# Transformer block with adjacency-masked attention, layer norms and a GELU MLP

A Trainium2 kernel in raw Bass, and a series of changes to it. Each change is traced through the code, then its result is given.

The kernel runs groups of two batch entries through a software pipeline: iteration `j` handles LN1, the Q, K and V projections and the first four score steps of group `j`, the rest of attention up to the first MLP layer of group `j - 1`, and the second MLP layer of group `j - 2`. Each engine runs its own `body(j)`, unrolled at both ends and inside `engine.Fori` in between. The projection, score and MLP products use hi and lo parts of their operands, and PSUM is divided into three shared dense banks, two score banks, two transpose banks and `pv_bank`. The table `DENSE_BANK` assigns units to banks, and `plan.uses` turns that order into the counts that `filled` and `read` must reach. All other ordering between the engines and the DMA queue comes from named semaphores with explicit counts.

## The inputs

The reference program's inputs, by name, type and shape:

~~~text
x: float32 [32, 256, 256]
adj: bool [32, 256, 256]
L0_gnn_ln1_g: float32 [256]
L0_gnn_ln1_b: float32 [256]
L0_gnn_ln2_g: float32 [256]
L0_gnn_ln2_b: float32 [256]
L0_gnn_Wq: float32 [256, 256]
L0_gnn_bq: float32 [256]
L0_gnn_Wk: float32 [256, 256]
L0_gnn_bk: float32 [256]
L0_gnn_Wv: float32 [256, 256]
L0_gnn_bv: float32 [256]
L0_gnn_Wo: float32 [256, 256]
L0_gnn_bo: float32 [256]
L0_gnn_W1: float32 [256, 1024]
L0_gnn_b1: float32 [1024]
L0_gnn_W2: float32 [1024, 256]
L0_gnn_b2: float32 [256]
~~~

## The kernel

This version passes the check below.

~~~python
from contextlib import ExitStack
import concourse.bass as bass
from concourse import mybir
ALU = mybir.AluOpType
ACT = mybir.ActivationFunctionType
AX = mybir.AxisListType
F32 = mybir.dt.float32
F32R = mybir.dt.float32r
U8 = mybir.dt.uint8
P = 128
HEADS = 8
LN_EPS = 1e-5
MASKED = 1e30
HUGE = 3e38
DENSE_BANK = {
    "W2_0": 1, "W2_1": 2, "RT0": 0, "LN1T0": 1, "RT1": 0, "LN1T1": 1, "RT2": 0, "QK0": 1, "QK1": 2, "RT3": 0,
    "Wo0": 1, "QK2": 0, "Wo1": 2, "QK3": 1, "V0": 0, "LN2T0": 2, "LN2T1": 0, "V1": 1,
    "W1_0": 2, "W1_1": 0, "W1_2": 1, "W1_3": 2, "W1_4": 0, "W1_5": 1, "W1_6": 2, "W1_7": 0,
}
DENSE_BANKS = 3
COPIED_BY_ACT = (0, 2, 5, 7, 9, 12, 15)
STEPS = 16
MLP_UNITS = (4, 4, 2, 2, 2, 2, 2, 1, 2, 2, 2, 1, 2, 1, 2, 1)
class Plan:
    def __init__(self, groups):
        self.groups = groups
        self.looped = (3, groups - 1)
    def has(self, j, back):
        return not isinstance(j, int) or 0 <= j - back < self.groups
    def units(self, j):
        def there(name):
            if name.startswith("W2"):
                return self.has(j, 2)
            if name[:2] in ("RT", "Wo", "W1") or name.startswith("LN2"):
                return self.has(j, 1)
            return self.has(j, 0)
        return [n for n in DENSE_BANK if there(n)]
    def bank(self, name):
        return DENSE_BANK[name]
    def uses(self, j, name, back=0):
        bank = self.bank(name)
        def in_iteration(k):
            return sum(self.bank(n) == bank for n in self.units(k))
        def before(k):
            return sum(in_iteration(i) for i in range(k))
        first = self.looped[0]
        units = self.units(j - back if isinstance(j, int) else first)
        here = sum(self.bank(n) == bank for n in units[: units.index(name) + 1])
        if isinstance(j, int):
            return before(j - back) + here
        each = in_iteration(first)
        return j * each + (before(first) + here - each * (first + back))
def wait(engine, semaphore, count):
    if isinstance(count, int) and count <= 0:
        return
    engine.wait_ge(semaphore, count)
def copied(step, by_act):
    return sum((s in COPIED_BY_ACT) == by_act for s in range(step + 1))
def gnn_block(nc, x, adj, columns, bo_row, b2_row, wq, wk, wv, wo, w1, w2, out):
    B, S, H = x.shape
    FF = w1.shape[1]
    HD = H // HEADS
    KC = H // P
    FC = FF // P
    GB = 2
    G = B // GB
    QT = S // P
    TOK = GB * S
    TILES = TOK // P
    QUADS = GB * KC
    assert (KC, FC, QT, HD, STEPS) == (2, 8, 2, 32, GB * HEADS)
    plan = Plan(G)
    SCALE = float(HD) ** -0.5
    STACK_DMAS = 2 * 4
    x_dram = x.rearrange("b (t p) h -> p (b t) h", p=P)
    out_dram = out.rearrange("b (t p) h -> p (b t) h", p=P)
    adj_dram = adj.rearrange("b (t p) k -> p (b t) k", p=P)
    with ExitStack() as ctx:
        def sb(name, shape, dt=F32):
            return ctx.enter_context(nc.sbuf_tensor(name, shape, dt))
        def psum(name):
            return ctx.enter_context(nc.psum_tensor(name, [P, 512], F32))
        def sem(name):
            return ctx.enter_context(nc.semaphore(name))
        split = {}
        for name, chunks, width in (("wq", KC, H), ("wk", KC, H), ("wv", KC, H), ("wo", KC, H),
                                    ("w1", KC, FF), ("w2", FC, H)):
            split[name] = (sb(f"{name}_hi", [P, chunks, width], F32R), sb(f"{name}_lo", [P, chunks, width], F32R))
        cols = sb("cols", [P, columns.shape[1]])
        qk_bias = sb("qk_bias", [P, 4])
        bv_col = sb("bv_col", [P, KC])
        b1_col = sb("b1_col", [P, FC])
        bo_all = sb("bo_all", [P, H])
        b2_all = sb("b2_all", [P, H])
        ident = sb("ident", [P, P])
        neg_half = sb("neg_half", [P, TILES])
        norm1 = sb("norm1", [P, TILES, H])
        norm1_hi = sb("norm1_hi", [P, KC, TOK], F32R)
        norm1_lo = sb("norm1_lo", [P, KC, TOK], F32R)
        proj = sb("proj", [P, KC, 4, TOK], F32R)
        stack = sb("stack", [P, 2, HEADS, TOK], F32R)
        v_nat = sb("v_nat", [P, GB, QT, H])
        adj_u8 = sb("adj_u8", [P, TILES, S], U8)
        mask_add = sb("mask_add", [P, TILES, S])
        neg_max = sb("neg_max", [P, STEPS, QT])
        row_sum = sb("row_sum", [P, STEPS, QT])
        row_inv = sb("row_inv", [P, 4, QT])
        inv_wide = sb("inv_wide", [P, QT, 4, HD])
        probs = sb("probs", [P, 4, QT, S])
        probs_t = sb("probs_t", [P, 8, 512])
        inv_t = sb("inv_t", [P, 2, S])
        attn = sb("attn", [P, 2, S])
        attn_hi = sb("attn_hi", [P, KC, TOK], F32R)
        attn_lo = sb("attn_lo", [P, KC, TOK], F32R)
        norm2_hi, norm2_lo = attn_hi, attn_lo
        x_mid = sb("x_mid", [P, TILES, H])
        norm2 = sb("norm2", [P, TILES, H])
        result = sb("result", [P, TILES, H])
        hidden = sb("hidden", [P, 2, TOK])
        hid_hi = sb("hid_hi", [P, FC, TOK], F32R)
        hid_lo = sb("hid_lo", [P, FC, TOK], F32R)
        stats1 = sb("stats1", [P, TILES, 6])
        stats2 = sb("stats2", [P, TILES, 6])
        moments1 = sb("moments1", [P, TILES, 2])
        moments2 = sb("moments2", [P, TILES, 2])
        var1 = sb("var1", [P, TILES])
        var2 = sb("var2", [P, TILES])
        rstd1 = sb("rstd1", [P, TILES])
        rstd2 = sb("rstd2", [P, TILES])
        raw = {
            "wq": probs[:, 0].rearrange("p a b -> p (a b)").rearrange("p (c n) -> p c n", c=KC),
            "wk": probs[:, 1].rearrange("p a b -> p (a b)").rearrange("p (c n) -> p c n", c=KC),
            "wv": probs[:, 2].rearrange("p a b -> p (a b)").rearrange("p (c n) -> p c n", c=KC),
            "wo": probs[:, 3].rearrange("p a b -> p (a b)").rearrange("p (c n) -> p c n", c=KC),
            "w1": probs_t[:, 0:4].rearrange("p a b -> p (a b)").rearrange("p (c n) -> p c n", c=KC),
            "w2": probs_t[:, 4:8].rearrange("p a b -> p (a b)").rearrange("p (c n) -> p c n", c=FC),
        }
        G1, BE1, G2, BE2, BQ, BK, BV, B1 = 0, 2, 4, 6, 8, 10, 12, 14
        score_bank = [psum(f"score_bank{i}") for i in range(2)]
        pt_bank = [psum(f"pt_bank{i}") for i in range(2)]
        pv_bank = psum("pv_bank")
        dense = [psum(f"dense{i}") for i in range(DENSE_BANKS)]
        consts_in = sem("consts_in")
        passed = sem("passed")
        w_in = {name: sem(f"{name}_in") for name in split}
        ident_ready, half_ready = sem("ident_ready"), sem("half_ready")
        bias_mm, biases_ready, bv_ready, bv_spread = (
            sem("bias_mm"), sem("biases_ready"), sem("bv_ready"), sem("bv_spread"))
        hi_by_dve, hi_by_act, weights_split = sem("hi_by_dve"), sem("hi_by_act"), sem("weights_split")
        x_ln1_in, x_mid_in, adj_in = sem("x_ln1_in"), sem("x_mid_in"), sem("adj_in")
        stats1_step, moments1_ready, var1_ready, rstd1_ready = (
            sem("stats1_step"), sem("moments1_ready"), sem("var1_ready"), sem("rstd1_ready"))
        stats2_step, moments2_ready, var2_ready, rstd2_ready = (
            sem("stats2_step"), sem("moments2_ready"), sem("var2_ready"), sem("rstd2_ready"))
        norm1_ready, norm2_ready = sem("norm1_ready"), sem("norm2_ready")
        norm1_hi_ready, norm2_hi_ready = sem("norm1_hi_ready"), sem("norm2_hi_ready")
        proj_hi_ready = sem("proj_hi_ready")
        stacked = [sem(f"stacked{pair}") for pair in range(HEADS // 2)]
        mask_ready = sem("mask_ready")
        scores_ready, max_ready, probs_ready = sem("scores_ready"), sem("max_ready"), sem("probs_ready")
        pt_filled, pt_by_act, pt_by_dve = sem("pt_filled"), sem("pt_by_act"), sem("pt_by_dve")
        inv_ready, wide_ready = sem("inv_ready"), sem("wide_ready")
        pv_done, attn_ready, attn_hi_ready, attn_lo_by_pool, attn_lo_by_dve = (
            sem("pv_done"), sem("attn_ready"), sem("attn_hi_ready"), sem("attn_lo_by_pool"), sem("attn_lo_by_dve"))
        x_biased, result_seeded = sem("x_biased"), sem("result_seeded")
        hid_hi_ready, hid_lo_by_pool, hid_lo_by_dve = (
            sem("hid_hi_ready"), sem("hid_lo_by_pool"), sem("hid_lo_by_dve"))
        stored = sem("stored")
        filled = [sem(f"filled{i}") for i in range(DENSE_BANKS)]
        read = [sem(f"read{i}") for i in range(DENSE_BANKS)]
        def run(engine, body):
            lo, hi = plan.looped
            for j in range(lo):
                body(j)
            with engine.Fori(lo, hi) as j:
                body(j)
            for j in range(hi, G + 2):
                body(j)
        def carried(engine):
            engine.sem_inc(passed, 1)
        def wait_filled(engine, j, unit, back=0):
            wait(engine, filled[plan.bank(unit)], plan.uses(j, unit, back))
        def wait_free(engine, j, unit):
            wait(engine, read[plan.bank(unit)], plan.uses(j, unit) - 1)
        def wait_read(engine, j, unit, back=0):
            wait(engine, read[plan.bank(unit)], plan.uses(j, unit, back))
        def bank_of(unit):
            return dense[plan.bank(unit)]
        def chunks_of(unit):
            return bank_of(unit)[:].rearrange("p (k s) -> p k s", k=KC)
        def hid_lo_count(group, f):
            ready = (hid_lo_by_pool, hid_lo_by_dve)[f % 2]
            return ready, FC // 2 * group + f // 2 + 1
        block = ctx.enter_context(nc.Block())
        @block.sync
        def _(sp):
            sp.dma_start(cols[:], columns).then_inc(consts_in, 16)
            sp.dma_start(bo_all[:], bo_row.partition_broadcast(P)).then_inc(consts_in, 16)
            sp.dma_start(b2_all[:], b2_row.partition_broadcast(P)).then_inc(consts_in, 16)
            sp.dma_start(norm1[:], x_dram[:, 0:TILES]).then_inc(x_ln1_in, 16)
            for name, w in (("wq", wq), ("wk", wk), ("wv", wv), ("wo", wo), ("w1", w1), ("w2", w2)):
                sp.dma_start(raw[name], w.rearrange("(c p) n -> p c n", p=P)).then_inc(w_in[name], 16)
            def body(j):
                if plan.has(j, 1):
                    wait(sp, norm2_ready, TILES * (j - 1))
                    carried(sp)
                    wait(sp, result_seeded, j - 1)
                    carried(sp)
                    sp.dma_start(x_mid[:], x_dram[:, bass.ds((j - 1) * TILES, TILES)]).then_inc(x_mid_in, 16)
                if plan.has(j, 0):
                    wait(sp, mask_ready, j)
                    carried(sp)
                    sp.dma_start(adj_u8[:], adj_dram[:, bass.ds(j * TILES, TILES)]).then_inc(adj_in, 16)
                if plan.has(j, 2):
                    for u in range(GB):
                        wait_read(sp, j, f"W2_{u}")
                        carried(sp)
                        sp.dma_start(out_dram[:, bass.ds((j - 2) * TILES + QT * u, QT)],
                                     result[:, QT * u:QT * u + QT]).then_inc(stored, 16)
                if plan.has(j, -1):
                    wait_filled(sp, j, "LN1T1")
                    carried(sp)
                    sp.dma_start(norm1[:], x_dram[:, bass.ds((j + 1) * TILES, TILES)]).then_inc(x_ln1_in, 16)
                if plan.has(j, 0):
                    wait(sp, scores_ready, STEPS * j)
                    carried(sp)
                    for c in range(KC):
                        wait_read(sp, j, f"QK{2 * c}")
                        carried(sp)
                        wait_read(sp, j, f"QK{2 * c + 1}")
                        carried(sp)
                        for g in range(4):
                            for r, parts in enumerate((slice(0, 3, 2), slice(0, 4, 3), slice(1, 3, 1), slice(1, 4, 2))):
                                sp.dma_start(stack[HD * r:HD * r + HD, :, 4 * c + g].bitcast(F32),
                                             proj[HD * g:HD * g + HD, c, parts].bitcast(F32)
                                             ).then_inc(stacked[2 * c + g // 2], 16)
            run(sp, body)
            sp.wait_ge(stored, 16 * GB * G)
        @block.tensor
        def _(pe):
            def beta_products(bank, names, beta):
                column = 0
                for name in names:
                    pe.wait_ge(w_in[name], 16)
                    for m in range(split[name][0].shape[2] // P):
                        for k in range(KC):
                            last = pe.matmul(bank[:, column:column + 1], raw[name][:, k, P * m:P * m + P],
                                             cols[:, beta + k:beta + k + 1], start=(k == 0), stop=(k == KC - 1))
                        column += 1
                last.then_inc(bias_mm, 1)
            pe.wait_ge(consts_in, 16 * 3)
            beta_products(pv_bank, ("wq", "wk", "wv"), BE1)
            pe.wait_ge(ident_ready, 2)
            def three(bank, lhs, rhs, chunks, release=None):
                n = 0
                for c in range(chunks):
                    for a, b in ((0, 0), (0, 1), (1, 0)):
                        last = pe.matmul(bank, lhs(a, c), rhs(b, c), start=(n == 0), stop=(n == 3 * chunks - 1))
                        n += 1
                if release is not None:
                    last.then_inc(release, 1)
            ln1 = (norm1_hi, norm1_lo)
            ln2 = (norm2_hi, norm2_lo)
            att = (attn_hi, attn_lo)
            hid = (hid_hi, hid_lo)
            def scores(a, t):
                b, h = t // HEADS, t % HEADS
                if t in (0, 2, 4, 6):
                    wait(pe, stacked[t // 2], 16 * STACK_DMAS * (a + 1))
                wait(pe, max_ready, 2 * (STEPS * a + t - 1))
                for q in range(QT):
                    last = pe.matmul(score_bank[t % 2][:, S * q:S * q + S],
                                     stack[:, 0, h, S * b + P * q:S * b + P * q + P],
                                     stack[:, 1, h, S * b:S * b + S], start=True, stop=True)
                last.then_inc(scores_ready, 1)
            def turn(j, t):
                a = j - 1
                wait(pe, probs_ready, 2 * (STEPS * a + t + 1))
                before, turns = (t - 2, a) if t >= 2 else (t - 2 + STEPS, a - 1)
                if before in COPIED_BY_ACT:
                    wait(pe, pt_by_act, turns * copied(STEPS - 1, True) + copied(before, True))
                else:
                    wait(pe, pt_by_dve, turns * copied(STEPS - 1, False) + copied(before, False))
                for k in range(QT):
                    for q in range(QT):
                        last = pe.transpose(pt_bank[t % 2][:, S * k + P * q:S * k + P * q + P],
                                            probs[:, t % 4, q, P * k:P * k + P], ident[:])
                last.then_inc(pt_filled, 1)
            def values(j, quad):
                a, b, c = j - 1, quad // KC, quad % KC
                if quad == 0:
                    wait_read(pe, j, "V0", back=1)
                    wait_read(pe, j, "V1", back=1)
                last_step = 4 * quad + 3
                wait(pe, pt_by_act, a * copied(STEPS - 1, True) + copied(last_step, True))
                wait(pe, pt_by_dve, a * copied(STEPS - 1, False) + copied(last_step, False))
                wait(pe, attn_ready, QUADS * a + quad)
                for k in range(QT):
                    for g in range(4):
                        h = 4 * c + g
                        last = pe.matmul(pv_bank[HD * g:HD * g + HD, S * (quad % 2):S * (quad % 2) + S],
                                         v_nat[:, b, k, HD * h:HD * h + HD],
                                         probs_t[:, (4 * quad + g) % 8, S * k:S * k + S],
                                         start=(k == 0), stop=(k == QT - 1))
                last.then_inc(pv_done, 1)
            def turn_inverse(j, quad):
                unit = f"RT{quad}"
                wait(pe, wide_ready, QUADS * (j - 1) + quad + 1)
                wait_free(pe, j, unit)
                for q in range(QT):
                    last = pe.transpose(bank_of(unit)[:, P * q:P * q + P],
                                        inv_wide[:, q].rearrange("p g d -> p (g d)"), ident[:])
                last.then_inc(filled[plan.bank(unit)], 1)
            def mlp_out(j, n):
                half, piece, u = n // (2 * FC), n // 2 % FC, n % 2
                unit, tile = f"W2_{half}", QT * half + u
                if piece == 0 and u == 0:
                    wait_free(pe, j, unit)
                if half == 0 and u == 0:
                    lo_ready, count = hid_lo_count(j - 2, piece)
                    wait(pe, hid_hi_ready, FC * (j - 2) + piece + 1)
                    wait(pe, lo_ready, count)
                for i, (a, b) in enumerate(((0, 0), (0, 1), (1, 0))):
                    last = pe.matmul(bank_of(unit)[:, H * u:H * u + H], hid[a][:, piece, P * tile:P * tile + P],
                                     split["w2"][b][:, piece, :], start=(piece == 0 and u == 0 and i == 0),
                                     stop=(piece == FC - 1 and i == 2), skip_group_check=True)
                if piece == FC - 1 and u == QT - 1:
                    last.then_inc(filled[plan.bank(unit)], 1)
            def turn_norm1(j, k):
                unit = f"LN1T{k}"
                wait_free(pe, j, unit)
                wait(pe, norm1_ready, TILES * (j + 1))
                for t in range(TILES):
                    last = pe.transpose(bank_of(unit)[:, P * t:P * t + P], norm1[:, t, P * k:P * k + P], ident[:])
                last.then_inc(filled[plan.bank(unit)], 1)
            def turn_norm2(j, b):
                unit = f"LN2T{b}"
                wait_free(pe, j, unit)
                for t in range(QT * b, QT * b + QT):
                    wait(pe, norm2_ready, TILES * (j - 1) + t + 1)
                    for k in range(KC):
                        last = pe.transpose(bank_of(unit)[:, S * k + P * (t % QT):S * k + P * (t % QT) + P],
                                            norm2[:, t, P * k:P * k + P], ident[:])
                last.then_inc(filled[plan.bank(unit)], 1)
            def project(j, m):
                unit, w = f"QK{m}", split["wk" if m % 2 else "wq"]
                if m == 0:
                    wait_read(pe, j, "LN1T0")
                    wait_read(pe, j, "LN1T1")
                wait_free(pe, j, unit)
                c = m // 2
                three(bank_of(unit)[:], lambda a, k: w[a][:, k, P * c:P * c + P], lambda b, k: ln1[b][:, k, :],
                      KC, filled[plan.bank(unit)])
            def project_v(j, b, tiles=range(QT)):
                unit = f"V{b}"
                if 0 in tiles:
                    wait_free(pe, j, unit)
                for t in tiles:
                    tile = QT * b + t
                    three(bank_of(unit)[:, H * t:H * t + H], lambda a, k: ln1[a][:, k, P * tile:P * tile + P],
                          lambda c, k: split["wv"][c][:, k, :], KC, filled[plan.bank(unit)] if t == QT - 1 else None)
            def project_out(j, b):
                unit = f"Wo{b}"
                done = QUADS * (j - 1) + KC * (b + 1)
                wait(pe, attn_hi_ready, done)
                wait(pe, (attn_lo_by_pool, attn_lo_by_dve)[b], KC * j)
                wait_free(pe, j, unit)
                for t in range(QT):
                    tile = QT * b + t
                    three(bank_of(unit)[:, H * t:H * t + H], lambda a, k: att[a][:, k, P * tile:P * tile + P],
                          lambda c, k: split["wo"][c][:, k, :], KC, filled[plan.bank(unit)] if t == QT - 1 else None)
            def mlp_in(j, f):
                unit, w = f"W1_{f}", split["w1"]
                if f == 0:
                    wait(pe, norm2_hi_ready, GB * j)
                wait_free(pe, j, unit)
                for n, (a, b, k) in enumerate([(a, 0, k) for k in range(KC) for a in (0, 1)] +
                                              [(0, 1, k) for k in range(KC)]):
                    if f == 0 and n == 2 * KC:
                        wait_read(pe, j, "LN2T0")
                        wait_read(pe, j, "LN2T1")
                    last = pe.matmul(bank_of(unit)[:], w[a][:, k, P * f:P * f + P], ln2[b][:, k, :],
                                     start=(n == 0), stop=(n == 3 * KC - 1))
                last.then_inc(filled[plan.bank(unit)], 1)
            def body(j):
                now, before, two_before = plan.has(j, 0), plan.has(j, 1), plan.has(j, 2)
                if isinstance(j, int) and j == 0:
                    beta_products(pt_bank[0], ("w1",), BE2)
                    pe.wait_ge(w_in["wo"], 16)
                    pe.wait_ge(bv_spread, 1)
                    for k in range(KC):
                        last = pe.matmul(pt_bank[1][:, 0:H], inv_t[:, 0, P * k:P * k + P], raw["wo"][:, k, :],
                                         start=(k == 0), stop=(k == KC - 1))
                    last.then_inc(bias_mm, 1)
                    pe.wait_ge(weights_split, 3)
                if isinstance(j, int) and j == 1:
                    pe.wait_ge(biases_ready, 3)
                    pe.wait_ge(weights_split, 6)
                n = 0
                for t in range(STEPS):
                    if before and 2 <= t < STEPS - 2:
                        scores(j - 1, t + 2)
                    for i in range(MLP_UNITS[t]):
                        if i == MLP_UNITS[t] // 2 and before and t >= 2:
                            turn(j, t - 2)
                        if two_before:
                            mlp_out(j, n)
                        n += 1
                    if now and t in (10, 13):
                        turn_norm1(j, (t - 10) // 3)
                    if before and t % 4 == 3 and t > 3:
                        turn_inverse(j, (t - 7) // 4)
                        values(j, (t - 7) // 4)
                if before:
                    turn(j, 14)
                if now:
                    project(j, 0)
                if before:
                    turn(j, 15)
                if now:
                    project(j, 1)
                if before:
                    turn_inverse(j, 3)
                    values(j, 3)
                    project_out(j, 0)
                if now:
                    project(j, 2)
                if before:
                    project_out(j, 1)
                if now:
                    project(j, 3)
                    project_v(j, 0)
                if before:
                    turn_norm2(j, 0)
                if now:
                    project_v(j, 1, (0,))
                if before:
                    turn_norm2(j, 1)
                if now:
                    project_v(j, 1, (1,))
                    scores(j, 0)
                    scores(j, 1)
                for f in range(FC):
                    if now and f >= FC - 2:
                        scores(j, f - (FC - 2) + 2)
                    if before:
                        mlp_in(j, f)
            run(pe, body)
        @block.scalar
        def _(act):
            for name in ("wo", "w2"):
                act.wait_ge(w_in[name], 16)
                nc.scalar.copy(split[name][0][:], raw[name]).then_inc(hi_by_act, 1)
            def exps(j, t):
                a = j - 1
                for q in range(QT):
                    wait(act, max_ready, 2 * (STEPS * a + t) + q + 1)
                    nc.scalar.activation(probs[:, t % 4, q, :], probs[:, t % 4, q, :], ACT.Exp,
                                         bias=neg_max[:, t, q:q + 1], scale=-1.0,
                                         accum_out=row_sum[:, t, q:q + 1]).then_inc(probs_ready, 1)
            def copy_turned(j, t):
                if t not in COPIED_BY_ACT:
                    return
                a = j - 1
                wait(act, pt_filled, STEPS * a + t + 1)
                wait(act, pv_done, QUADS * a + t // 4 - 1)
                nc.scalar.copy(probs_t[:, t % 8, :], pt_bank[t % 2][:]).then_inc(pt_by_act, 1)
            def copy_inverse(j, quad):
                unit = f"RT{quad}"
                wait_filled(act, j, unit)
                wait(act, attn_ready, QUADS * (j - 1) + quad - 1)
                nc.scalar.copy(inv_t[:, quad % 2, :], bank_of(unit)[:, 0:S]).then_inc(read[plan.bank(unit)], 1)
            def split_attn(j, quad):
                b, c = quad // KC, quad % KC
                if quad == 0 and plan.has(j, 2):
                    wait_filled(act, j, "W1_7", back=1)
                wait(act, attn_ready, QUADS * (j - 1) + quad + 1)
                nc.scalar.copy(attn_hi[:, c, S * b:S * b + S], attn[:, quad % 2, :]).then_inc(attn_hi_ready, 1)
            def split_norm1(j, k):
                wait_filled(act, j, f"LN1T{k}")
                if k == 0 and plan.has(j, 1):
                    wait_filled(act, j, "V1", back=1)
                nc.scalar.copy(norm1_hi[:, k, :], bank_of(f"LN1T{k}")[:]).then_inc(norm1_hi_ready, 1)
            def split_norm2(j, b):
                wait_filled(act, j, f"LN2T{b}")
                if b == 0:
                    wait_filled(act, j, "Wo1")
                nc.scalar.copy(norm2_hi[:, :, S * b:S * b + S], chunks_of(f"LN2T{b}")).then_inc(norm2_hi_ready, 1)
            def split_proj(j, m):
                unit = f"QK{m}"
                wait_filled(act, j, unit)
                if m % 2 == 0:
                    wait(act, stacked[m], 16 * STACK_DMAS * j)
                    wait(act, stacked[m + 1], 16 * STACK_DMAS * j)
                nc.scalar.activation(proj[:, m // 2, 2 * (m % 2), :], bank_of(unit)[:], ACT.Identity,
                                     bias=qk_bias[:, 2 * (m % 2) + m // 2:2 * (m % 2) + m // 2 + 1],
                                     scale=1.0).then_inc(proj_hi_ready, 1)
            def copy_v(j, b):
                unit = f"V{b}"
                wait_filled(act, j, unit)
                wait(act, pv_done, QUADS * j)
                nc.scalar.copy(v_nat[:, b].rearrange("p t h -> p (t h)"),
                               bank_of(unit)[:]).then_inc(read[plan.bank(unit)], 1)
            def gelu(j, f):
                unit = f"W1_{f}"
                wait_filled(act, j, unit)
                lo_ready, count = hid_lo_count(j - 1, f)
                wait(act, lo_ready, count - 1)
                nc.scalar.activation(hidden[:, f % 2, :], bank_of(unit)[:], ACT.Gelu, bias=b1_col[:, f:f + 1],
                                     scale=1.0).then_inc(read[plan.bank(unit)], 1)
            def body(j):
                now, before = plan.has(j, 0), plan.has(j, 1)
                if isinstance(j, int) and j == 0:
                    act.wait_ge(biases_ready, 1)
                for t in range(STEPS):
                    if before:
                        if t == 0 and isinstance(j, int) and j == 1:
                            act.wait_ge(biases_ready, 3)
                        exps(j, t)
                        if t >= 2:
                            copy_turned(j, t - 2)
                        if t in (9, 13):
                            split_attn(j, (t - 9) // 4)
                        if t % 4 == 3 and t > 3:
                            copy_inverse(j, (t - 7) // 4)
                    if now and t in (11, 14):
                        split_norm1(j, (t - 11) // 3)
                if before:
                    copy_turned(j, 14)
                    split_attn(j, 2)
                    copy_turned(j, 15)
                if now:
                    split_proj(j, 0)
                    split_proj(j, 1)
                if before:
                    copy_inverse(j, 3)
                    split_attn(j, 3)
                if now:
                    split_proj(j, 2)
                    split_proj(j, 3)
                    copy_v(j, 0)
                if before:
                    split_norm2(j, 0)
                    split_norm2(j, 1)
                if now:
                    copy_v(j, 1)
                if before:
                    for f in range(FC):
                        gelu(j, f)
            run(act, body)
        @block.vector
        def _(dve):
            def split_weight(number, name, gain=None):
                hi, lo = split[name]
                dve.wait_ge(w_in[name], 16)
                if gain is None:
                    dve.wait_ge(hi_by_act, {"wo": 1, "w2": 2}[name])
                    nc.vector.tensor_tensor(lo[:], raw[name], hi[:].bitcast(F32), ALU.subtract).then_inc(weights_split, 1)
                    return
                for k in range(KC):
                    nc.vector.tensor_scalar(hi[:, k, :], raw[name][:, k, :], cols[:, gain + k:gain + k + 1], None,
                                            ALU.mult).then_inc(hi_by_dve, 1)
                for k in range(KC):
                    dve.wait_ge(hi_by_dve, KC * number + k + 1)
                    last = nc.vector.scalar_tensor_tensor(
                        out=lo[:, k, :], in0=raw[name][:, k, :], scalar=cols[:, gain + k:gain + k + 1],
                        in1=hi[:, k, :].bitcast(F32), op0=ALU.mult, op1=ALU.subtract)
                last.then_inc(weights_split, 1)
            def row_moments(stats, step, moments, ready, first, tiles, group):
                for t in range(first, first + tiles):
                    wait(dve, step, TILES * group + t + 1)
                    carried(dve)
                    last = nc.vector.bn_aggr(moments[:, t, :], stats[:, t, :])
                last.then_inc(ready, 1)
            def ln1_statistics(j, t):
                if t == 0:
                    wait(dve, x_ln1_in, 16 * (j + 1))
                nc.vector.bn_stats(stats1[:, t, :], norm1[:, t, :]).then_inc(stats1_step, 1)
                if t == TILES - 1:
                    row_moments(stats1, stats1_step, moments1, moments1_ready, 0, TILES, j)
            def ln2_normalise(j, b):
                for t in range(QT * b, QT * b + QT):
                    wait(dve, rstd2_ready, GB * (j - 1) + t // QT + 1)
                    nc.vector.tensor_scalar(norm2[:, t, :], x_mid[:, t, :], moments2[:, t, 0:1], rstd2[:, t:t + 1],
                                            ALU.subtract, ALU.mult).then_inc(norm2_ready, 1)
            def maxima(a, t):
                b = t // HEADS
                if t == 0:
                    wait(dve, mask_ready, a + 1)
                wait(dve, scores_ready, STEPS * a + t + 1)
                wait(dve, pt_filled, STEPS * a + t - 3)
                carried(dve)
                for q in range(QT):
                    nc.vector.tensor_tensor_reduce(probs[:, t % 4, q, :], score_bank[t % 2][:, S * q:S * q + S], mask_add[:, QT * b + q, :], -SCALE, HUGE, ALU.add,
                                                   ALU.min, neg_max[:, t, q:q + 1]).then_inc(max_ready, 1)
            def copy_turned(j, t):
                if t in COPIED_BY_ACT:
                    return
                a = j - 1
                wait(dve, pt_filled, STEPS * a + t + 1)
                wait(dve, pv_done, QUADS * a + t // 4 - 1)
                nc.vector.tensor_copy(probs_t[:, t % 8, :], pt_bank[t % 2][:]).then_inc(pt_by_dve, 1)
            def invert(j, quad):
                a = j - 1
                wait(dve, wide_ready, QUADS * a + quad)
                wait(dve, probs_ready, 2 * (STEPS * a + 4 * quad + 4))
                nc.vector.reciprocal(row_inv[:], row_sum[:, 4 * quad:4 * quad + 4, :]).then_inc(inv_ready, 1)
                if quad > 0:
                    wait_filled(dve, j, f"RT{quad - 1}")
                wait(dve, inv_ready, QUADS * a + quad + 1)
                nc.vector.tensor_copy(inv_wide[:], row_inv[:].rearrange("p g q -> p q g").unsqueeze(3)
                                      .broadcast_to([P, QT, 4, HD])).then_inc(wide_ready, 1)
            def normalise(j, quad):
                wait(dve, pv_done, QUADS * (j - 1) + quad + 1)
                wait_read(dve, j, f"RT{quad}")
                wait(dve, attn_hi_ready, QUADS * (j - 1) + quad - 1)
                if quad in (2, 3):
                    wait(dve, attn_lo_by_pool, KC * (j - 1) + quad - 1)
                nc.vector.tensor_tensor(attn[:, quad % 2, :], pv_bank[:, S * (quad % 2):S * (quad % 2) + S],
                                        inv_t[:, quad % 2, :], ALU.mult).then_inc(attn_ready, 1)
            def split_attn(j, quad):
                b, c = quad // KC, quad % KC
                wait(dve, attn_ready, QUADS * (j - 1) + quad + 1)
                wait(dve, attn_hi_ready, QUADS * (j - 1) + quad + 1)
                nc.vector.tensor_tensor(attn_lo[:, c, S * b:S * b + S], attn[:, quad % 2, :],
                                        attn_hi[:, c, S * b:S * b + S].bitcast(F32),
                                        ALU.subtract).then_inc(attn_lo_by_dve, 1)
            def split_norm1(j, k):
                unit = f"LN1T{k}"
                wait(dve, norm1_hi_ready, KC * j + k + 1)
                nc.vector.tensor_tensor(norm1_lo[:, k, :], bank_of(unit)[:], norm1_hi[:, k, :].bitcast(F32),
                                        ALU.subtract).then_inc(read[plan.bank(unit)], 1)
            def split_norm2(j, b):
                unit = f"LN2T{b}"
                wait(dve, norm2_hi_ready, GB * (j - 1) + b + 1)
                nc.vector.tensor_tensor(norm2_lo[:, :, S * b:S * b + S], chunks_of(unit),
                                        norm2_hi[:, :, S * b:S * b + S].bitcast(F32),
                                        ALU.subtract).then_inc(read[plan.bank(unit)], 1)
            def split_proj(j, m):
                unit = f"QK{m}"
                wait(dve, proj_hi_ready, 4 * j + m + 1)
                nc.vector.scalar_tensor_tensor(
                    out=proj[:, m // 2, 2 * (m % 2) + 1, :], in0=bank_of(unit)[:],
                    scalar=qk_bias[:, 2 * (m % 2) + m // 2:2 * (m % 2) + m // 2 + 1],
                    in1=proj[:, m // 2, 2 * (m % 2), :].bitcast(F32), op0=ALU.add, op1=ALU.subtract).then_inc(read[plan.bank(unit)], 1)
            def add_attention(j, b):
                unit = f"Wo{b}"
                wait(dve, x_biased, j)
                wait_filled(dve, j, unit)
                tiles = x_mid[:, QT * b:QT * b + QT, :].rearrange("p t h -> p (t h)")
                nc.vector.tensor_tensor(tiles, bank_of(unit)[:], tiles, ALU.add).then_inc(read[plan.bank(unit)], 1)
                wait_read(dve, j, unit)
                for t in range(QT * b, QT * b + QT):
                    nc.vector.bn_stats(stats2[:, t, :], x_mid[:, t, :]).then_inc(stats2_step, 1)
                row_moments(stats2, stats2_step, moments2, moments2_ready, QT * b, QT, j - 1)
            def add_mlp(j, half):
                unit = f"W2_{half}"
                wait(dve, result_seeded, j - 1)
                wait_filled(dve, j, unit)
                tiles = result[:, QT * half:QT * half + QT, :].rearrange("p t h -> p (t h)")
                nc.vector.tensor_tensor(tiles, bank_of(unit)[:], tiles, ALU.add).then_inc(read[plan.bank(unit)], 1)
            def round_hidden(j, f):
                wait_read(dve, j, f"W1_{f}")
                nc.vector.tensor_copy(hid_hi[:, f, :], hidden[:, f % 2, :]).then_inc(hid_hi_ready, 1)
                if f % 2 == 1:
                    wait(dve, hid_hi_ready, FC * (j - 1) + f + 1)
                    nc.vector.tensor_tensor(hid_lo[:, f, :], hidden[:, f % 2, :], hid_hi[:, f, :].bitcast(F32),
                                            ALU.subtract).then_inc(hid_lo_by_dve, 1)
            def body(j):
                now, before, two_before = (plan.has(j, back) for back in (0, 1, 2))
                if isinstance(j, int) and j == 0:
                    dve.wait_ge(bias_mm, 2)
                    nc.vector.tensor_tensor(b1_col[:], pt_bank[0][:, 0:FC], cols[:, B1:B1 + FC],
                                            ALU.add).then_inc(biases_ready, 1)
                    dve.wait_ge(bias_mm, 3)
                    nc.vector.tensor_tensor(bo_all[:], pt_bank[1][:, 0:H], bo_all[:], ALU.add).then_inc(biases_ready, 1)
                for t in range(STEPS):
                    if before:
                        if 2 <= t < STEPS - 2:
                            maxima(j - 1, t + 2)
                        if t >= 2:
                            copy_turned(j, t - 2)
                        if t % 4 == 1 and t > 1:
                            invert(j, (t - 5) // 4)
                        if t % 4 == 0 and t > 4:
                            normalise(j, (t - 8) // 4)
                    if now:
                        if t < TILES:
                            ln1_statistics(j, t)
                        if t in (11, 14):
                            split_norm1(j, (t - 11) // 3)
                    if two_before and t == 7:
                        add_mlp(j, 0)
                if before:
                    invert(j, 3)
                    copy_turned(j, 14)
                if two_before:
                    add_mlp(j, 1)
                if before:
                    normalise(j, 2)
                if now:
                    split_proj(j, 0)
                if before:
                    split_attn(j, 2)
                    copy_turned(j, 15)
                if now:
                    split_proj(j, 1)
                if before:
                    normalise(j, 3)
                    split_attn(j, 3)
                    add_attention(j, 0)
                if now:
                    split_proj(j, 2)
                if before:
                    add_attention(j, 1)
                    ln2_normalise(j, 0)
                if now:
                    split_proj(j, 3)
                if before:
                    ln2_normalise(j, 1)
                    split_norm2(j, 0)
                    split_norm2(j, 1)
                if isinstance(j, int) and j == 0:
                    split_weight(3, "w1", G2)
                    split_weight(None, "wo")
                    split_weight(None, "w2")
                if now:
                    maxima(j, 0)
                    maxima(j, 1)
                for f in range(FC):
                    if before:
                        round_hidden(j, f)
                    if now and f >= FC - 2:
                        maxima(j, f - (FC - 2) + 2)
            dve.wait_ge(consts_in, 16 * 3)
            split_weight(0, "wq", G1)
            split_weight(1, "wk", G1)
            split_weight(2, "wv", G1)
            dve.wait_ge(bias_mm, 1)
            nc.vector.tensor_tensor(bv_col[:], pv_bank[:, 4:4 + KC], cols[:, BV:BV + KC], ALU.add).then_inc(bv_ready, 1)
            nc.vector.tensor_tensor(qk_bias[:], pv_bank[:, 0:4], cols[:, BQ:BQ + 4], ALU.add).then_inc(biases_ready, 1)
            dve.wait_ge(bv_ready, 1)
            nc.vector.tensor_copy(inv_t[:, 0, :].rearrange("p (k m) -> p k m", k=KC),
                                  bv_col[:].unsqueeze(2).broadcast_to([P, KC, P])).then_inc(bv_spread, 1)
            run(dve, body)
        @block.gpsimd
        def _(pool):
            nc.gpsimd.memset(neg_half[:], -0.5).then_inc(half_ready, 1)
            nc.gpsimd.memset(ident[:], 0.0).then_inc(ident_ready, 1)
            pool.wait_ge(ident_ready, 1)
            nc.gpsimd.affine_select(out=ident[:], in_=ident[:], compare_op=ALU.not_equal, fill=1.0, base=0,
                                    pattern=[[-1, P]], channel_multiplier=1).then_inc(ident_ready, 1)
            pool.wait_ge(half_ready, 1)
            def inverse_deviation(moments, var, var_ready, rstd, ready, first, count, number):
                tiles = slice(first, first + count)
                carried(pool)
                nc.gpsimd.tensor_scalar(var[:, tiles], moments[:, tiles, 1], LN_EPS, 1.0, ALU.add,
                                        ALU.mult).then_inc(var_ready, 1)
                wait(pool, var_ready, number)
                nc.gpsimd.tensor_tensor(rstd[:, tiles], var[:, tiles], neg_half[:, tiles], ALU.pow).then_inc(ready, 1)
            def split_attn(j, c):
                wait(pool, attn_hi_ready, QUADS * (j - 1) + c + 1)
                nc.gpsimd.tensor_tensor(attn_lo[:, c, 0:S], attn[:, c, :], attn_hi[:, c, 0:S].bitcast(F32),
                                        ALU.subtract).then_inc(attn_lo_by_pool, 1)
            def body(j):
                now, before, two_before = (plan.has(j, back) for back in (0, 1, 2))
                if two_before:
                    wait(pool, stored, 16 * GB * (j - 2))
                    nc.gpsimd.tensor_tensor(result[:], x_mid[:], b2_all[:].unsqueeze(1).broadcast_to([P, TILES, H]),
                                            ALU.add).then_inc(result_seeded, 1)
                if now:
                    wait(pool, moments1_ready, j + 1)
                    inverse_deviation(moments1, var1, var1_ready, rstd1, rstd1_ready, 0, TILES, j + 1)
                    wait(pool, rstd1_ready, j + 1)
                    carried(pool)
                    for t in range(TILES):
                        nc.gpsimd.tensor_scalar(norm1[:, t, :], norm1[:, t, :], moments1[:, t, 0:1],
                                                rstd1[:, t:t + 1], ALU.subtract, ALU.mult).then_inc(norm1_ready, 1)
                if before:
                    if isinstance(j, int) and j == 1:
                        pool.wait_ge(biases_ready, 3)
                    wait(pool, x_mid_in, 16 * j)
                    nc.gpsimd.tensor_tensor(x_mid[:], x_mid[:], bo_all[:].unsqueeze(1).broadcast_to([P, TILES, H]),
                                            ALU.add).then_inc(x_biased, 1)
                    for c in range(KC):
                        split_attn(j, c)
                if now:
                    wait(pool, adj_in, 16 * (j + 1))
                    wait(pool, max_ready, 2 * STEPS * j)
                    carried(pool)
                    nc.gpsimd.tensor_scalar(mask_add[:], adj_u8[:], -1.0, MASKED, ALU.add,
                                            ALU.mult).then_inc(mask_ready, 1)
                if before:
                    for b in range(GB):
                        wait(pool, moments2_ready, GB * (j - 1) + b + 1)
                        inverse_deviation(moments2, var2, var2_ready, rstd2, rstd2_ready, QT * b, QT,
                                          GB * (j - 1) + b + 1)
                    for f in range(0, FC, 2):
                        wait(pool, hid_hi_ready, FC * (j - 1) + f + 1)
                        nc.gpsimd.tensor_tensor(hid_lo[:, f, :], hidden[:, f % 2, :], hid_hi[:, f, :].bitcast(F32),
                                                ALU.subtract).then_inc(hid_lo_by_pool, 1)
            run(pool, body)
def columns_of(*vectors):
    import numpy as np
    return np.ascontiguousarray(np.concatenate([v.reshape(-1, P).T for v in vectors], axis=1))
def kernel(x, adj, L0_gnn_ln1_g, L0_gnn_ln1_b, L0_gnn_ln2_g, L0_gnn_ln2_b, L0_gnn_Wq, L0_gnn_bq, L0_gnn_Wk,
           L0_gnn_bk, L0_gnn_Wv, L0_gnn_bv, L0_gnn_Wo, L0_gnn_bo, L0_gnn_W1, L0_gnn_b1, L0_gnn_W2, L0_gnn_b2):
    import numpy as np
    from concourse import bacc
    from concourse.bass_utils import run_bass_kernel_spmd
    columns = columns_of(*(np.asarray(v) for v in (
        L0_gnn_ln1_g, L0_gnn_ln1_b, L0_gnn_ln2_g, L0_gnn_ln2_b, L0_gnn_bq, L0_gnn_bk, L0_gnn_bv, L0_gnn_b1)))
    inputs = {
        "x": x, "adj": adj, "columns": columns,
        "bo_row": np.asarray(L0_gnn_bo), "b2_row": np.asarray(L0_gnn_b2),
        "wq": L0_gnn_Wq, "wk": L0_gnn_Wk, "wv": L0_gnn_Wv, "wo": L0_gnn_Wo, "w1": L0_gnn_W1, "w2": L0_gnn_W2,
    }
    nc = bacc.Bacc("TRN2", target_bir_lowering=False, num_devices=1)
    arrays, args = {}, []
    for name, a in inputs.items():
        a = np.ascontiguousarray(a)
        arrays[f"in_{name}"] = a
        args.append(nc.dram_tensor(f"in_{name}", a.shape, mybir.dt.from_np(a.dtype), kind="ExternalInput").ap())
    args.append(nc.dram_tensor("out", np.asarray(x).shape, F32, kind="ExternalOutput").ap())
    gnn_block(nc, *args)
    return run_bass_kernel_spmd(nc, [arrays], core_ids=[0]).results[0]["out"]
~~~

## The check

Each version is built for the chip and then run in the instruction-level simulator with its race detector on. The run must end, and the outputs must be finite and agree with the reference within bounds. A version can fail by a data race (a PSUM bank conflict among them), a semaphore race, a deadlock, NaN or inf, wrong values, a read of memory that it has not written, or a refusal by the build. The simulator fills memory that was never written with NaN and refuses most reads of bytes that still belong to an earlier tile.

## Change 1, to the kernel above

~~~diff
--- before.py
+++ after.py
@@ -14,7 +14,7 @@
 HUGE = 3e38
 DENSE_BANK = {
     "W2_0": 1, "W2_1": 2, "RT0": 0, "LN1T0": 1, "RT1": 0, "LN1T1": 1, "RT2": 0, "QK0": 1, "QK1": 2, "RT3": 0,
-    "Wo0": 1, "QK2": 0, "Wo1": 2, "QK3": 1, "V0": 0, "LN2T0": 2, "LN2T1": 0, "V1": 1,
+    "Wo0": 1, "QK2": 0, "Wo1": 2, "QK3": 1, "V0": 0, "LN2T0": 1, "V1": 2, "LN2T1": 0,
     "W1_0": 2, "W1_1": 0, "W1_2": 1, "W1_3": 2, "W1_4": 0, "W1_5": 1, "W1_6": 2, "W1_7": 0,
 }
 DENSE_BANKS = 3
@@ -194,6 +194,7 @@
         block = ctx.enter_context(nc.Block())
         @block.sync
         def _(sp):
+            sp.dma_start(norm1[:], x_dram[:, 0:TILES]).then_inc(x_ln1_in, 16)
             sp.dma_start(cols[:], columns).then_inc(consts_in, 16)
             sp.dma_start(bo_all[:], bo_row.partition_broadcast(P)).then_inc(consts_in, 16)
             sp.dma_start(b2_all[:], b2_row.partition_broadcast(P)).then_inc(consts_in, 16)
@@ -430,6 +431,7 @@
                 if now:
                     project(j, 3)
                     project_v(j, 0)
+                    project_v(j, 1, (0,))
                 if before:
                     turn_norm2(j, 0)
                 if now:
~~~

The change moves `LN2T0` and `V1` to other dense banks and lists `V1` before `LN2T1`, adds a load of `norm1` at the head of the sync queue, and adds a `project_v(j, 1, (0,))` call before `turn_norm2(j, 0)`. Two things are to be checked: whether `V1`'s bank holds both tiles' complete sums when `copy_v` reads it, and whether each `x_ln1_in` wait in `ln1_statistics` covers every load of `norm1` issued by then.

`V1` now maps to bank 2, after `Wo1` and before `W1_0`. `project_v(j, 1, (0,))` runs twice before `project_v(j, 1, (1,))`. Each run writes columns 0 to 255 with `start=(n == 0)`, so the second overwrites the first with the same sum. Tile 1's start clears `has_written` bits and not data, as the Trainium skill's PSUM page states. `filled[2]` rises once, after tile 1, so `copy_v` reads two complete sums.

`sp.dma_start(norm1[:], x_dram[:, 0:TILES])` now stands twice in the prelude, with three constant loads and no wait between. Each adds 16 to `x_ln1_in`, making 32, while `ln1_statistics(0, 0)` awaits 16. The skill's page "DMA: Bandwidth & Descriptors" states that one queue does not order the writes of two DMAs; only a completion wait does.

The two writes of `norm1` therefore race. Their values are equal. Iteration 1's wait for 32 is likewise already met, a second fault reached only after both prelude loads were issued.

Verdict: it fails with a data race.

Result: the version failed with a data race.

~~~text
RaceCondition: Single-core race (core 0)
WRITE(norm1) without proper synchronization with prior op WRITE(norm1) that updates x_ln1_in to 16, but this WRITE only waited on x_ln1_in >= 0. Both are SDMA packets (numbered per (queue, engine) ring, over the whole run, in the order their producers registered them): prior is packets on HWDGE queue of SP (qSPDynamicHW) engines 0,1,2,3,4,5,6,7,8,9,10,11,12,13,14,15 (#0 on engine 0); current is packets on HWDGE queue of SP (qSPDynamicHW) engines 0,1,2,3,4,5,6,7,8,9,10,11,12,13,14,15 (#4 on engine 0): same ring (engine 0), but no packet from #0 up to (not including) #4 carries DMB or WB, and a  [cut]
[cut]
~~~

## Change 2, to the kernel above

~~~diff
--- before.py
+++ after.py
@@ -717,10 +717,14 @@
                 if now:
                     split_proj(j, 3)
                 if before:
-                    ln2_normalise(j, 1)
                     split_norm2(j, 0)
                     split_norm2(j, 1)
                 if isinstance(j, int) and j == 0:
+                    dve.wait_ge(bias_mm, 2)
+                    nc.vector.tensor_tensor(b1_col[:], pt_bank[0][:, 0:FC], cols[:, B1:B1 + FC],
+                                            ALU.add).then_inc(biases_ready, 1)
+                    dve.wait_ge(bias_mm, 3)
+                    nc.vector.tensor_tensor(bo_all[:], pt_bank[1][:, 0:H], bo_all[:], ALU.add).then_inc(biases_ready, 1)
                     split_weight(3, "w1", G2)
                     split_weight(None, "wo")
                     split_weight(None, "w2")
~~~

The change takes the `ln2_normalise(j, 1)` call out of the vector engine's body and places a copy of the `b1_col` and `bo_all` bias additions before the late weight splits of iteration 0. Two things are to be checked: whether `bo_all` equals `bo_row` plus the `pt_bank[1]` product when it is added to `x_mid`, and whether `norm2_ready` reaches each count that `turn_norm2` awaits.

In iteration 0 the vector body starts with `b1_col` and `bo_all`, after `bias_mm` reaches 2 and 3. The inserted lines repeat both. `b1_col` is recomputed from `pt_bank[0]` and `cols`, so it keeps its value. `bo_all` is also an input of its own addition, so it becomes `bo_row` plus twice the `pt_bank[1]` product. `biases_ready` ends at 5, and no wait asks for more than 3. That wrong bias only shows in outputs, which are compared after the run ends.

`ln2_normalise(j, b)` is the only source of `norm2_ready` and adds 2 per call. With only `b = 0` left, iteration 1 brings it to 2. `turn_norm2(1, 0)` awaits 1 and 2 and proceeds; `turn_norm2(1, 1)` awaits 3.

The next increments stand in `ln2_normalise(2, 0)`, behind the vector engine's `split_norm2(1, 1)`. That waits for `norm2_hi_ready` 2, which the scalar engine gives after `LN2T1` is filled, and the tensor engine fills `LN2T1` only after `norm2_ready` 3. The circle closes in iteration 1.

Verdict: it deadlocks.

Result: the version deadlocked.

~~~text
DeadlockException: Deadlock detected!
simulate(): machine quiescent with 32 timeline(s) still parked — deadlock:
  core 0 I-160: parked on SemWait { wait: SyncWait { sync_type: semaphore, id: 129, ant_name: Some("norm2_ready"), wait_mode: sem_ge_imm, wait_value: Some(4), wait_reg: None }, receive_overhead_ns: 0 }
  core 0 I-3314: parked on SemWait { wait: SyncWait { sync_type: semaphore, id: 157, ant_name: Some("filled0"), wait_mode: sem_ge_imm, wait_value: Some(9), wait_reg: None }, receive_overhead_ns: 8 }
  core 0 I-3316: parked on DeviceAcquire { device: Engine { engine: Activation, component: WAIT_STAGE }, role: OTHER, parts: DeviceParts { mask: 65535, mode: 0 } }
[cut]
~~~

## Change 3, to the kernel above

~~~diff
--- before.py
+++ after.py
@@ -14,7 +14,7 @@
 HUGE = 3e38
 DENSE_BANK = {
     "W2_0": 1, "W2_1": 2, "RT0": 0, "LN1T0": 1, "RT1": 0, "LN1T1": 1, "RT2": 0, "QK0": 1, "QK1": 2, "RT3": 0,
-    "Wo0": 1, "QK2": 0, "Wo1": 2, "QK3": 1, "V0": 0, "LN2T0": 2, "LN2T1": 0, "V1": 1,
+    "Wo0": 1, "QK2": 0, "Wo1": 2, "QK3": 1, "V0": 0, "LN2T0": 1, "V1": 2, "LN2T1": 0,
     "W1_0": 2, "W1_1": 0, "W1_2": 1, "W1_3": 2, "W1_4": 0, "W1_5": 1, "W1_6": 2, "W1_7": 0,
 }
 DENSE_BANKS = 3
@@ -194,10 +194,10 @@
         block = ctx.enter_context(nc.Block())
         @block.sync
         def _(sp):
+            sp.dma_start(norm1[:], x_dram[:, 0:TILES]).then_inc(x_ln1_in, 16)
             sp.dma_start(cols[:], columns).then_inc(consts_in, 16)
             sp.dma_start(bo_all[:], bo_row.partition_broadcast(P)).then_inc(consts_in, 16)
             sp.dma_start(b2_all[:], b2_row.partition_broadcast(P)).then_inc(consts_in, 16)
-            sp.dma_start(norm1[:], x_dram[:, 0:TILES]).then_inc(x_ln1_in, 16)
             for name, w in (("wq", wq), ("wk", wk), ("wv", wv), ("wo", wo), ("w1", w1), ("w2", w2)):
                 sp.dma_start(raw[name], w.rearrange("(c p) n -> p c n", p=P)).then_inc(w_in[name], 16)
             def body(j):
@@ -430,14 +430,13 @@
                 if now:
                     project(j, 3)
                     project_v(j, 0)
+                    project_v(j, 1, (0,))
                 if before:
                     turn_norm2(j, 0)
                 if now:
-                    project_v(j, 1, (0,))
+                    project_v(j, 1, (1,))
                 if before:
                     turn_norm2(j, 1)
-                if now:
-                    project_v(j, 1, (1,))
                     scores(j, 0)
                     scores(j, 1)
                 for f in range(FC):
@@ -572,12 +571,12 @@
                     carried(dve)
                     last = nc.vector.bn_aggr(moments[:, t, :], stats[:, t, :])
                 last.then_inc(ready, 1)
-            def ln1_statistics(j, t):
+            def ln1_statistics(group, t):
                 if t == 0:
-                    wait(dve, x_ln1_in, 16 * (j + 1))
+                    wait(dve, x_ln1_in, 16 * (group + 1))
                 nc.vector.bn_stats(stats1[:, t, :], norm1[:, t, :]).then_inc(stats1_step, 1)
                 if t == TILES - 1:
-                    row_moments(stats1, stats1_step, moments1, moments1_ready, 0, TILES, j)
+                    row_moments(stats1, stats1_step, moments1, moments1_ready, 0, TILES, group)
             def ln2_normalise(j, b):
                 for t in range(QT * b, QT * b + QT):
                     wait(dve, rstd2_ready, GB * (j - 1) + t // QT + 1)
@@ -684,11 +683,8 @@
                             invert(j, (t - 5) // 4)
                         if t % 4 == 0 and t > 4:
                             normalise(j, (t - 8) // 4)
-                    if now:
-                        if t < TILES:
-                            ln1_statistics(j, t)
-                        if t in (11, 14):
-                            split_norm1(j, (t - 11) // 3)
+                    if now and t in (11, 14):
+                        split_norm1(j, (t - 11) // 3)
                     if two_before and t == 7:
                         add_mlp(j, 0)
                 if before:
@@ -730,8 +726,12 @@
                 for f in range(FC):
                     if before:
                         round_hidden(j, f)
+                    if plan.has(j, -1) and 1 <= f <= TILES:
+                        ln1_statistics(j + 1, f - 1)
                     if now and f >= FC - 2:
                         maxima(j, f - (FC - 2) + 2)
+            for t in range(TILES):
+                ln1_statistics(0, t)
             dve.wait_ge(consts_in, 16 * 3)
             split_weight(0, "wq", G1)
             split_weight(1, "wk", G1)
~~~

The change moves `LN2T0` and `V1` to other dense banks, loads `norm1` first, computes LN1 statistics one group ahead, moves up both `V1` tiles, and puts `scores(j, 0)` and `scores(j, 1)` under `if before`. Two things are to be checked: whether `moments1` is overwritten only after the pool's last read of the previous group, and whether `scores_ready` reaches every count that `maxima` awaits.

The pool's last read of `moments1` for group `j` is its fourth `norm1` normalisation, which brings `norm1_ready` to `TILES * (j + 1)`. `turn_norm1` awaits that count before filling `LN1T1`, and the sync queue awaits that fill before loading group `j + 1`. `ln1_statistics(j + 1, 0)` waits for that load, `x_ln1_in` at 16·(j + 2), so `bn_aggr` overwrites `moments1` only after the pool has finished.

`scores(j, 0)` and `scores(j, 1)` now sit under `if before:`. In iteration 0 `before` is false, so neither is issued. The later loop still runs under `now`, so the tensor engine's first score call of group 0 is `scores(0, 2)`. Its `wait(pe, max_ready, 2 * (STEPS * a + t - 1))` asks for 2.

Only `maxima` raises `max_ready`, by 2 per call. The vector engine reaches `maxima(0, 0)` first, which awaits `scores_ready` 1. That count is still 0: its first increment belongs to `scores(0, 2)`, which awaits `max_ready` 2 from `maxima(0, 0)`. Each engine waits for the other, and iteration 0 never ends.

Verdict: it deadlocks.

Result: the version deadlocked.

~~~text
DeadlockException: Deadlock detected!
simulate(): machine quiescent with 25 timeline(s) still parked — deadlock:
  core 0 I-115: parked on SemWait { wait: SyncWait { sync_type: semaphore, id: 158, ant_name: Some("filled1"), wait_mode: sem_ge_imm, wait_value: Some(6), wait_reg: None }, receive_overhead_ns: 0 }
  core 0 I-3190: parked on DeviceAcquire { device: Engine { engine: Activation, component: WAIT_STAGE }, role: OTHER, parts: DeviceParts { mask: 65535, mode: 0 } }
  core 0 I-3190: parked on SemWait { wait: SyncWait { sync_type: semaphore, id: 139, ant_name: Some("max_ready"), wait_mode: sem_ge_imm, wait_value: Some(1), wait_reg: None }, receive_overhead_ns: 8 }
  core 0 I-3192: parked on DeviceAcquire { device: Engine { engine: Activation, component: WAIT_STAGE }, role: OTHER, parts: DeviceParts { mask: 65535, mode: 0 } }
[cut]
~~~

## Change 4, to the kernel above

~~~diff
--- before.py
+++ after.py
@@ -14,7 +14,7 @@
 HUGE = 3e38
 DENSE_BANK = {
     "W2_0": 1, "W2_1": 2, "RT0": 0, "LN1T0": 1, "RT1": 0, "LN1T1": 1, "RT2": 0, "QK0": 1, "QK1": 2, "RT3": 0,
-    "Wo0": 1, "QK2": 0, "Wo1": 2, "QK3": 1, "V0": 0, "LN2T0": 2, "LN2T1": 0, "V1": 1,
+    "Wo0": 1, "QK2": 0, "Wo1": 2, "QK3": 1, "V0": 0, "LN2T0": 1, "V1": 2, "LN2T1": 0,
     "W1_0": 2, "W1_1": 0, "W1_2": 1, "W1_3": 2, "W1_4": 0, "W1_5": 1, "W1_6": 2, "W1_7": 0,
 }
 DENSE_BANKS = 3
@@ -194,10 +194,10 @@
         block = ctx.enter_context(nc.Block())
         @block.sync
         def _(sp):
+            sp.dma_start(norm1[:], x_dram[:, 0:TILES]).then_inc(x_ln1_in, 16)
             sp.dma_start(cols[:], columns).then_inc(consts_in, 16)
             sp.dma_start(bo_all[:], bo_row.partition_broadcast(P)).then_inc(consts_in, 16)
             sp.dma_start(b2_all[:], b2_row.partition_broadcast(P)).then_inc(consts_in, 16)
-            sp.dma_start(norm1[:], x_dram[:, 0:TILES]).then_inc(x_ln1_in, 16)
             for name, w in (("wq", wq), ("wk", wk), ("wv", wv), ("wo", wo), ("w1", w1), ("w2", w2)):
                 sp.dma_start(raw[name], w.rearrange("(c p) n -> p c n", p=P)).then_inc(w_in[name], 16)
             def body(j):
@@ -430,14 +430,14 @@
                 if now:
                     project(j, 3)
                     project_v(j, 0)
+                    project_v(j, 1, (0,))
                 if before:
                     turn_norm2(j, 0)
                 if now:
-                    project_v(j, 1, (0,))
+                    project_v(j, 1, (1,))
                 if before:
                     turn_norm2(j, 1)
                 if now:
-                    project_v(j, 1, (1,))
                     scores(j, 0)
                     scores(j, 1)
                 for f in range(FC):
@@ -572,12 +572,12 @@
                     carried(dve)
                     last = nc.vector.bn_aggr(moments[:, t, :], stats[:, t, :])
                 last.then_inc(ready, 1)
-            def ln1_statistics(j, t):
+            def ln1_statistics(group, t):
                 if t == 0:
-                    wait(dve, x_ln1_in, 16 * (j + 1))
+                    wait(dve, x_ln1_in, 16 * (group + 1))
                 nc.vector.bn_stats(stats1[:, t, :], norm1[:, t, :]).then_inc(stats1_step, 1)
                 if t == TILES - 1:
-                    row_moments(stats1, stats1_step, moments1, moments1_ready, 0, TILES, j)
+                    row_moments(stats1, stats1_step, moments1, moments1_ready, 0, TILES, group)
             def ln2_normalise(j, b):
                 for t in range(QT * b, QT * b + QT):
                     wait(dve, rstd2_ready, GB * (j - 1) + t // QT + 1)
@@ -684,11 +684,8 @@
                             invert(j, (t - 5) // 4)
                         if t % 4 == 0 and t > 4:
                             normalise(j, (t - 8) // 4)
-                    if now:
-                        if t < TILES:
-                            ln1_statistics(j, t)
-                        if t in (11, 14):
-                            split_norm1(j, (t - 11) // 3)
+                    if now and t in (11, 14):
+                        split_norm1(j, (t - 11) // 3)
                     if two_before and t == 7:
                         add_mlp(j, 0)
                 if before:
@@ -730,8 +727,12 @@
                 for f in range(FC):
                     if before:
                         round_hidden(j, f)
+                    if plan.has(j, -1) and 1 <= f <= TILES:
+                        ln1_statistics(j + 1, f - 1)
                     if now and f >= FC - 2:
                         maxima(j, f - (FC - 2) + 2)
+            for t in range(TILES):
+                ln1_statistics(0, t)
             dve.wait_ge(consts_in, 16 * 3)
             split_weight(0, "wq", G1)
             split_weight(1, "wk", G1)
~~~

The change moves `LN2T0` and `V1` to other dense banks and lists `V1` before `LN2T1`, issues `V1`'s tiles earlier, loads `norm1` first, and computes LN1 statistics one group ahead at the end of each iteration that has a next group. Two things are to be checked: whether `moments1` is overwritten only after the pool's last read of the previous group, and whether `V1`'s bank stays untouched by other units from its first matmul until `copy_v` reads it.

The pool reads `moments1` in `inverse_deviation` and in its four `norm1` normalisations, the last of which brings `norm1_ready` to `TILES * (j + 1)`. `turn_norm1` awaits that count, and `wait_filled(sp, j, "LN1T1")` holds the load of group `j + 1` behind it. With one prelude load and one per iteration, that load takes `x_ln1_in` to 16·(j + 2), exactly what `ln1_statistics(j + 1, 0)` awaits. The `bn_aggr` writes follow, so they come after the pool's last read. No wait of the sync queue before that load needs a later vector instruction, so the earlier statistics close no circle. The `plan.has(j, -1)` guard and the prelude loop cover groups 0 to G − 1 once each.

`V1` is now in bank 2. Its first tile passes `wait_free`, which needs the read of `Wo1`, or of `QK1` in iteration 0. Between its tiles and after them, `LN2T0` goes to bank 1, `LN2T1` to bank 0 and scores to `score_bank`. Tile 1's start clears bits and leaves tile 0's finished data, by the Trainium skill's PSUM page. `V1` raises `filled[2]` only after tile 1. The next bank-2 unit, `W1_0`, or `QK1` of iteration 1 after iteration 0, awaits the `read` increment from `copy_v(j, 1)`. Both places hold.

Verdict: it passes the check.

Result: the version passed the check.
